# A change to a kernel

A Trainium2 kernel in raw Bass. Each change is traced through the code before it is run; then its result is given, and at the end why.

## The inputs

From the reference program:

~~~python
kernel_name = 'mk_sandwich_d2_jaxref_r8_48b1c0'
~~~

The reference program's inputs, by name, type and shape:

~~~text
L0_attn_x: float32 [2, 1024, 128]
L0_attn_mem: float32 [64, 128]
L0_attn_wq: float32 [128, 128]
L0_attn_wk: float32 [128, 128]
L0_attn_wv: float32 [128, 128]
L0_attn_wo: float32 [128, 128]
L0_attn_w1: float32 [512, 128]
L0_attn_b1: float32 [512]
L0_attn_w2: float32 [128, 512]
L0_attn_b2: float32 [128]
L0_attn_lin1: float32 [128, 128]
L0_attn_lin2: float32 [128, 128]
L0_attn_alpha: float32 []
L0_attn_theta: float32 []
L0_ffn_router_w: float32 [8, 128]
L0_ffn_Wg: float32 [8, 352, 128]
L0_ffn_Wu: float32 [8, 352, 128]
L0_ffn_Wd: float32 [8, 128, 352]
L1_attn_Wd_q_w: float32 [128, 64]
L1_attn_Wd_q_b: float32 [64]
L1_attn_Wu_q_w: float32 [64, 128]
L1_attn_Wu_q_b: float32 [128]
L1_attn_Wq_r_w: float32 [64, 128]
L1_attn_Wq_r_b: float32 [128]
L1_attn_Wk_r_w: float32 [128, 128]
L1_attn_Wk_r_b: float32 [128]
L1_attn_Wd_kv_w: float32 [128, 64]
L1_attn_Wd_kv_b: float32 [64]
L1_attn_Wu_k_w: float32 [64, 128]
L1_attn_Wu_k_b: float32 [128]
L1_attn_Wu_v_w: float32 [64, 128]
L1_attn_Wu_v_b: float32 [128]
L1_attn_Wo_w: float32 [128, 128]
L1_attn_Wo_b: float32 [128]
L1_ffn_W_r: float32 [128, 128]
L1_ffn_W_k: float32 [128, 128]
L1_ffn_W_v: float32 [128, 128]
L1_ffn_mu_r: float32 [128]
L1_ffn_mu_k: float32 [128]
~~~

## The kernel

This version passes the check below. Parts that the changes do not touch are left out, as marked.

~~~python
from contextlib import ExitStack
import numpy as np
import concourse.bass as bass
from concourse import mybir
F32 = mybir.dt.float32
BF16 = mybir.dt.bfloat16
U32 = mybir.dt.uint32
ALU = mybir.AluOpType
ACT = mybir.ActivationFunctionType
AX = mybir.AxisListType
P = 128
B, S, D = 2, 1024, 128
# ... lines 13 to 16 left out
TOK = B * S
TT = TOK // P
# ... lines 19 to 23 left out
E, TOPK, I = 8, 2, 352
NH1, DH1 = 16, 8
DC = 64
NB = 512
NJT = TOK // NB
EPS = 1e-5
PACK_A = [("woT", D), ("wqT", D), ("wkT", D), ("wvT", D), ("ident", P), ("headmask", NH0), ("b1row", HID),
          ("b2row", D), ("alpha", 1), ("theta", 1), ("b1col", HC), ("b2col", 1), ("ones", 1), ("masks", 3 * KW), ("ones3", P),
          ("w1T", HID), ("w2", HID), ("w2T", HID)]
PACK_B = [("lin1T", D), ("lin2T", D), ("routerT", E), ("expert_no", E),
          ("WgT", E * I), ("WuT", E * I), ("WdT", E * I // P * D)]
PACK_C = [("Wdown", D), ("Wuq", D), ("Wqr", D), ("Wqr_sw", D), ("Wuk", D), ("Wkr", D), ("Wkr_sw", D), ("Wuv", D),
          ("b_down", 1), ("b_uq", 1), ("b_qr", 1), ("b_qr_sw", 1), ("b_uk", 1), ("b_kr", 1), ("b_kr_sw", 1),
          ("b_uv_row", D), ("WoL1", D), ("b_o_row", D), ("cos", S), ("sin", S),
          ("W_rT", D), ("W_kT", D), ("W_vT", D), ("mu_r", 1), ("mu_k", 1)]
def offsets(pack):
    at, out = 0, {}
    for name, n in pack:
        out[name] = (at, n)
        at += n
    return out, at
class Count:
    def __init__(self, sem):
        self.sem, self.n = sem, 0
    def add(self, ins):
        self.n += 1
        ins.then_inc(self.sem, 1)
        return self.n
def build(nc, packA, packB, packC, x_in, mem, out):
    offA, nA = offsets(PACK_A)
    offB, nB = offsets(PACK_B)
    offC, nC = offsets(PACK_C)
    ctx = ExitStack()
    with ctx:
        def sb(name, shape, dt=F32, c=ctx):
            return c.enter_context(nc.sbuf_tensor(name, shape, dt))
        def sem(name):
            return ctx.enter_context(nc.semaphore(name))
        WA = sb("WA", [P, nA])
        WB = sb("WB", [P, nB])
        held = [(offA, WA), (offB, WB)]
        def w(name):
            for off, t in held:
                if name in off:
                    a, n = off[name]
                    return t[:, a:a + n]
        ident = w("ident")
        idb = sb("idb", [P, P], BF16)
        X = sb("X", [P, TT, D])
        Y = sb("Y", [P, TT, D])
        stats, mv = sb("y_stats", [P, TT, 6]), sb("y_mv", [P, TT, 2])
        epsc = sb("epsc", [P, 1])
        ps = ctx.enter_context(nc.psum_tensor("ps", [P, 8, NB], F32))
        loaded_a, loaded_b, loaded_c, loaded_x = sem("loaded_a"), sem("loaded_b"), sem("loaded_c"), sem("loaded_x")
        y_summed, y_stats_done = sem("y_summed"), sem("y_stats_done")
        norm_sems = {n: sem("rn_" + n) for n in (*NORM_SEMS, "xn_scalar", "xn_vector")}
        def y_statistics(k):
            return RowStatistics(stats, mv, y_summed, y_stats_done, TT * k)
        def norm(number, c, banks, out=None, places=None):
            return ResidualNorm(nc, c, norm_sems, ident, ps, X, Y, y_statistics(number), epsc, number, banks, out, places)
# ... lines 84 to 97 stand in the diff
    for t in range(tiles):
        dve.wait_ge(chain.sem, last - tiles + 1 + t)
        n = chain.add(dve.bn_aggr(mv[:, t, :], stats[:, t, :]))
    return n
class RowStatistics:
    def __init__(self, stats, mv, summed, done, base):
        self.stats, self.mv, self.summed, self.done, self.base = stats, mv, summed, done, base
    def sums(self, dve, src, j):
        for n in range(4):
            dve.bn_stats(self.stats[:, bass.ds(4 * j + n, 1), :].rearrange("p o k -> p (o k)"),
                         src[:, bass.ds(4 * j + n, 1), :].rearrange("p o k -> p (o k)")).then_inc(self.summed, 1)
    def results(self, dve, j):
        for t in range(4 * j, 4 * j + 4):
            dve.wait_ge(self.summed, self.base + t + 1)
            dve.bn_aggr(self.mv[:, t, :], self.stats[:, t, :]).then_inc(self.done, 1)
    def block(self, dve, src, j):
        self.sums(dve, src, j)
        self.results(dve, j)
    def wait_all(self, dve):
        dve.wait_ge(self.done, self.base + TT)
NORM_SEMS = {"std_ready": TT // 4, "factors": TT // 2, "std2_ready": TT // 4, "factors2": TT // 2, "xp_ready": TT, "x_summed": TT, "x_stats": TT,
             "x_ready": TT // 4, "turned": TT // 4, "evac": TT // 4, "stored": 0}
XN_BY_SCALAR = (3, 1, 3, 0)
class ResidualNorm:
    def __init__(self, nc, c, sems, ident, ps, X, Y, y_stat, epsc, number, banks, out=None, places=None):
        def sb(name, shape, dt=F32):
            return c.enter_context(nc.sbuf_tensor("r%d_" % number + name, shape, dt))
        self.sems, self.ident, self.ps, self.X, self.Y, self.epsc = sems, ident, ps, X, Y, epsc
        self.number, self.banks, self.out, self.y_stat, self.mv = number, banks, out, y_stat, y_stat.mv
        self.std, self.rstd, self.shift = sb("std", [P, TT, 1]), sb("rstd", [P, TT, 1]), sb("shift", [P, TT, 1])
        self.XP, self.XN = places or (sb("XP", [P, TT, D]), None if out is not None else sb("XN", [P, TT, D]))
        if out is None:
            self.mv2 = sb("mv2", [P, TT, 2])
            self.own = RowStatistics(sb("stats2", [P, TT, 6]), self.mv2, sems["x_summed"], sems["x_stats"], TT * number)
            self.std2, self.rstd2, self.shift2 = sb("std2", [P, TT, 1]), sb("rstd2", [P, TT, 1]), sb("shift2", [P, TT, 1])
    def at_least(self, eng, name, value):
        if name == "xn_scalar":
            base = 4 * sum(XN_BY_SCALAR[:self.number])
        elif name == "xn_vector":
            base = sum(TT - 4 * n for n in XN_BY_SCALAR[:self.number])
        else:
            base = NORM_SEMS[name] * self.number
        eng.wait_ge(self.sems[name], base + value)
    def factors(self, dve, j, src, std, rstd, shift, deviation, ready):
        g = slice(4 * j, 4 * j + 4)
        self.at_least(dve, deviation, j + 1)
        dve.reciprocal(rstd[:, g, :], std[:, g, :]).then_inc(self.sems[ready], 1)
        self.at_least(dve, ready, 2 * j + 1)
        dve.scalar_tensor_tensor(out=shift[:, g, :], in0=src[:, g, 0:1], scalar=-1.0, in1=rstd[:, g, :],
                                 op0=ALU.mult, op1=ALU.mult).then_inc(self.sems[ready], 1)
    def factors_y(self, dve, j):
        self.factors(dve, j, self.mv, self.std, self.rstd, self.shift, "std_ready", "factors")
    def factors_x(self, dve, j):
        self.factors(dve, j, self.mv2, self.std2, self.rstd2, self.shift2, "std2_ready", "factors2")
    def sum_x(self, dve, j):
        for t in range(4 * j, 4 * j + 4):
            dve.scalar_tensor_tensor(out=self.XP[:, t, :], in0=self.Y[:, t, :], scalar=self.rstd[:, t, :], in1=self.X[:, t, :],
                                     op0=ALU.mult, op1=ALU.add).then_inc(self.sems["xp_ready"], 1)
        self.at_least(dve, "xp_ready", 4 * j + 4)
        self.own.block(dve, self.XP, j)
    def sum_tile(self, dve, t):
        dve.scalar_tensor_tensor(out=self.XP[:, t, :], in0=self.Y[:, t, :], scalar=self.rstd[:, t, :], in1=self.X[:, t, :],
                                 op0=ALU.mult, op1=ALU.add).then_inc(self.sems["xp_ready"], 1)
        self.at_least(dve, "xp_ready", t + 1)
        dve.bn_stats(self.own.stats[:, t, :], self.XP[:, t, :]).then_inc(self.own.summed, 1)
    def xn_by_vector(self, dve, j):
        self.at_least(dve, "factors2", 2 * j + 2)
# ... lines 165 to 167 left out
    def vector(self, dve, begun=False):
        if not begun:
            for j in range(NJT):
                self.factors_y(dve, j)
            self.sum_x(dve, 0)
        for j in range(1, NJT):
            self.sum_x(dve, j)
            if not (begun and j == 1):
                self.factors_x(dve, j - 1)
        self.factors_x(dve, NJT - 1)
        self.xn_by_vector(dve, NJT - 1)
    def deviation_y(self, act, j):
        g = slice(4 * j, 4 * j + 4)
        act.wait_ge(self.y_stat.done, self.y_stat.base + 4 * j + 4)
        act.activation(self.std[:, g, :], self.mv[:, g, 1:2], ACT.Sqrt, bias=self.epsc[:, :]).then_inc(self.sems["std_ready"], 1)
    def deviation_x(self, act, j):
        g = slice(4 * j, 4 * j + 4)
        self.at_least(act, "x_stats", 4 * j + 4)
        act.activation(self.std2[:, g, :], self.mv2[:, g, 1:2], ACT.Sqrt, bias=self.epsc[:, :]).then_inc(self.sems["std2_ready"], 1)
# ... lines 187 to 189 left out
    def xnt_of(self, act, j, XNT):
        self.at_least(act, "turned", j + 1)
        act.activation(XNT[:, NB * j:NB * (j + 1)], self.ps[:, self.banks[j], :], ACT.Copy).then_inc(self.sems["evac"], 1)
    def scalar(self, act, XNT, after, begun=False):
        if not begun:
            for j in range(NJT):
                self.deviation_y(act, j)
            self.deviation_x(act, 0)
        for j in range(NJT):
            if j + 1 < NJT:
                self.deviation_x(act, j + 1)
                self.at_least(act, "factors2", 2 * j + 2)
                self.scaled(act, j, self.XN, self.XP, self.rstd2, self.shift2, "xn_scalar")
            if j:
                self.xnt_of(act, j - 1, XNT)
                after(j - 1)
        self.xnt_of(act, NJT - 1, XNT)
        after(NJT - 1)
    def gpsimd(self, pool):
        for j in range(NJT):
            g = slice(4 * j, 4 * j + 4)
            self.at_least(pool, "factors", 2 * j + 2)
            self.at_least(pool, "xp_ready", 4 * j + 4)
            pool.tensor_tensor(self.X[:, g, :], self.XP[:, g, :], self.shift[:, g, :].to_broadcast([P, 4, D]),
                               ALU.add).then_inc(self.sems["x_ready"], 1)
        self.at_least(pool, "x_ready", NJT)
    def turn(self, pe, j):
        for n in range(4):
            t = 4 * j + n
            if j < XN_BY_SCALAR[self.number]:
                self.at_least(pe, "xn_scalar", t + 1)
            else:
                self.at_least(pe, "xn_vector", t + 1 - 4 * XN_BY_SCALAR[self.number])
            ins = pe.transpose(self.ps[:, self.banks[j], P * n:P * (n + 1)], self.XN[:, t, :], self.ident)
        ins.then_inc(self.sems["turned"], 1)
    def last_by_scalar(self, act, j):
        self.at_least(act, "factors", 2 * j + 2)
        self.scaled(act, j, self.XP, self.Y, self.rstd, self.shift, "xp_ready")
    def last_by_vector(self, dve, j):
        self.at_least(dve, "factors", 2 * j + 2)
        for t in range(4 * j, 4 * j + 4):
            dve.tensor_scalar(self.XP[:, t, :], self.Y[:, t, :], self.rstd[:, t, :], self.shift[:, t, :], ALU.mult,
                              ALU.add).then_inc(self.sems["xn_vector"], 1)
    def last_sum(self, dve, j):
        g = slice(4 * j, 4 * j + 4)
        if j < NJT // 2:
            self.at_least(dve, "xp_ready", 4 * j + 4)
        else:
            self.at_least(dve, "xn_vector", 4 * (j - NJT // 2) + 4)
        dve.tensor_tensor(self.X[:, g, :], self.X[:, g, :], self.XP[:, g, :], ALU.add).then_inc(self.sems["x_ready"], 1)
    def store(self, sp):
        rows = self.out.rearrange("(t p) d -> p t d", p=P)
        for j in range(NJT):
            self.at_least(sp, "x_ready", j + 1)
            sp.dma_start(rows[:, 4 * j:4 * j + 4, :], self.X[:, 4 * j:4 * j + 4, :]).then_inc(self.sems["stored"], 16)
        self.at_least(sp, "stored", 16 * NJT)
def first_layer(nc, sem, w, ident, idb, ps, X, Y, n0, epsc, WA, WB, packA, packB, x_in, mem,
                loaded_a, loaded_b, loaded_x):
    SCALE = 1.0 / float(np.sqrt(DH0).astype(np.float32))
    with ExitStack() as c0:
        def sb(name, shape, dt=F32):
            return c0.enter_context(nc.sbuf_tensor(name, shape, dt))
# ... lines 252 to 256 left out
        with ExitStack() as c:
            def sbi(name, shape, dt=F32):
                return c.enter_context(nc.sbuf_tensor(name, shape, dt))
# ... lines 260 to 282 left out
            with nc.Block() as block:
# ... lines 284 to 295 left out
                def _(pool):
# ... lines 297 to 303 left out
                    pool.tensor_copy(idb[:, :], ident).then_inc(cast, 1)
# ... lines 305 to 400 left out
                def _(pe):
                    pe.wait_ge(loaded_a, 16)
                    pe.wait_ge(mem_in, 32)
                    def turn(j):
                        if j >= 2:
                            pe.wait_ge(xt_ready, j - 1)
                        for t in range(4 * j, min(4 * j + 4, T0)):
                            pe.wait_ge(xn_ready, t + 1)
                            ins = pe.transpose(ps[:, j % 2, P * (t % 4):P * (t % 4 + 1)], XN[:, t, :], ident)
# ... lines 410 to 448 left out
            with nc.Block() as block:
                @block.tensor
                def _(pe):
                    pe.wait_ge(cast, 4)
                    for s in range(T0 + 2):
                        t, g, l = s, s - 1, s - 2
                        if t < T0:
# ... lines 456 to 459 left out
                            for k in range(2):
# ... lines 461 to 463 left out
                                ins = pe.matmul(dst, idb[:, :], masks[:, m, :, :], start=False, stop=True)
# ... lines 465 to 475 left out
                        if 0 <= g < T0:
# ... lines 477 to 479 left out
                            for k in range(HC):
                                ins = pe.transpose(ps[:, HB, P * k:P * (k + 1)], H2[:, g % 2, P * k:P * (k + 1)], ident)
                            ins.then_inc(q["ht_ready"], 1)
                        if t < T0:
                            for h in range(NH0):
                                pe.wait_ge(q["p_ready"], NH0 * t + max(h + 1, 2))
                                pe.transpose(ps[:, SB[0], P * h:P * (h + 1)], Pm[:, h, 0:P], ident)
                            for h in range(NH0):
                                pe.transpose(ps[0:WIN, SB[1], P * h:P * (h + 1)], Pm[:, h, P:KW], ident).then_inc(q["pt_ready"], 1)
# ... lines 489 to 496 left out
                        if t < T0:
# ... lines 498 to 500 left out
                            pe.matmul(ps[:, OB, P:2 * P], rwide[:, :, :].rearrange("p h d -> p (h d)"), ident,
# ... lines 502 to 507 left out
                        if 0 <= g < T0:
                            pe.wait_ge(q["err_ready"], g + 1)
                            pe.transpose(ps[:, EB, P:2 * P], err[:, :], ident).then_inc(q["errt_psum"], 1)
# ... lines 511 to 626 left out
        updated_mlp(nc, sem, w, ident, ps, XT, OT, dzsum, errsum, G1, G2, Y, n0, loaded_b)
def updated_mlp(nc, sem, w, ident, ps, XT, OT, dzsum, errsum, G1, G2, Y, n0, loaded_b):
    y_stat = n0.y_stat
    with ExitStack() as c:
        def sb(name, shape, dt=F32):
            return c.enter_context(nc.sbuf_tensor("um_" + name, shape, dt))
# ... lines 633 to 650 left out
        with nc.Block() as block:
            @block.vector
            def _(dve):
# ... lines 654 to 674 left out
                for j in range(NJ):
# ... lines 676 to 692 left out
                    if j:
                        dve.wait_ge(y_ready, j)
                        y_stat.block(dve, Y, j - 1)
                for j in range(NJ - 1):
                    n0.factors_y(dve, j)
                n0.sum_x(dve, 0)
                dve.wait_ge(y_ready, NJ)
                y_stat.block(dve, Y, NJ - 1)
                n0.factors_x(dve, 0)
                n0.factors_y(dve, NJ - 1)
                n0.at_least(dve, "factors", 2 * NJ)
                n0.at_least(dve, "factors2", 2)
            @block.tensor
            def _(pe):
# ... lines 707 to 711 left out
                for k in range(HC):
                    ins = pe.transpose(ps[:, 1, P * k:P * (k + 1)], g2s[:, P * k:P * (k + 1)], ident)
# ... lines 714 to 727 left out
                for j in range(NJ):
# ... lines 729 to 746 left out
                    for n in range(4):
                        ins = pe.transpose(ps[:, 6, P * n:P * (n + 1)], mg[:, P * n:P * (n + 1)], ident)
# ... lines 749 to 752 left out
            def _(act):
                def y_of(j):
                    act.wait_ge(turned, j + 1)
                    act.activation(Y[:, 4 * j:4 * j + 4, :], ps[:, 6, :].rearrange("p (t d) -> p t d", d=D), ACT.Copy,
# ... lines 757 to 775 left out
                for j in range(NJ - 1):
                    n0.deviation_y(act, j)
                y_of(NJ - 1)
                n0.deviation_x(act, 0)
                n0.deviation_y(act, NJ - 1)
# ... lines 781 to 785 left out
def experts(nc, sem, w, ident, ps, XNT, Y, n0, n1, y_stat, loaded_b, WC, packC, loaded_c):
    with ExitStack() as c:
        def sb(name, shape, dt=F32):
            return c.enter_context(nc.sbuf_tensor("ex_" + name, shape, dt))
# ... lines 790 to 820 left out
        with nc.Block() as block:
            @block.tensor
            def _(pe):
                def logits(j):
                    n0.at_least(pe, "evac", j + 1)
                    wait(pe, lt_out, j)
                    pe.matmul(ps[0:E, TB, :], w("routerT"), XNT[:, NB * j:NB * (j + 1)], start=True, stop=True).then_inc(lt_ready, 1)
                def turn_logits(j):
                    pe.wait_ge(lt_out, j + 1)
                    for t in range(4 * j, 4 * j + 4):
                        ins = pe.transpose(ps[:, YB, E * t:E * (t + 1)], LT[:, P * t:P * (t + 1)], ident[0:E, 0:E])
                    if j == NJT - 1:
                        ins.then_inc(logits_ready, 1)
                pe.wait_ge(loaded_b, 16)
                for j in range(NJT):
# ... lines 836 to 840 left out
                turn_logits(NJT - 2)
                logits(NJT - 1)
                turn_logits(NJT - 1)
                def gate_up(i, ch):
                    n = NC * i + ch
                    x = XNT[:, bass.ds(NB * i, NB)]
# ... lines 847 to 856 left out
                def turn(i):
# ... lines 858 to 861 left out
                    for n in range(4):
                        ins = pe.transpose(ps[:, TB, P * n:P * (n + 1)], yT[:, P * n:P * (n + 1)], ident)
                    ins.then_inc(turned, 1)
                def body(i, first):
                    for ch in range(NC):
                        gate_up(i, ch)
                        if ch == 1 and first:
                            pe.wait_ge(comb_ready, 1)
                            pe.transpose(ps[:, TB, 0:P], COMB[:, :, :].rearrange("p t e -> p (t e)"), ident).then_inc(ct_psum, 1)
# ... lines 871 to 884 left out
            def _(act):
# ... lines 886 to 888 left out
                n0.scalar(act, XNT, lambda j: logits_out(j - 1) if j else None, begun=True)
                logits_out(NJT - 1)
# ... lines 891 to 898 left out
                def y_of(i):
                    wait(act, turned, i + 1)
                    act.activation(Y[:, bass.ds(4 * i, 4), :], ps[:, TB, :].rearrange("p (t d) -> p t d", d=D),
                                   ACT.Copy).then_inc(y_out, 1)
                def body(i, first, last):
                    for ch in range(NC):
# ... lines 905 to 912 left out
                        if last and ch == 8:
                            for j in range(NJ - 1):
                                n1.deviation_y(act, j)
                        if last and ch == 18:
                            for j in range(NJ - 1):
                                n1.deviation_x(act, j)
                        if last and ch == NC - 1:
                            n1.at_least(act, "factors2", 2)
                            n1.scaled(act, 0, n1.XN, n1.XP, n1.rstd2, n1.shift2, "xn_scalar")
# ... lines 922 to 942 left out
            def _(dve):
                n0.vector(dve, begun=True)
# ... lines 945 to 967 left out
                def body(i, first, last):
                    for ch in range(NC):
# ... lines 970 to 973 left out
                            e, a, b = rest
                            wait(dve, silu_ready, n + 1)
                            wait(dve, cb_ready, 16 * (E * i + e + 1))
                            dve.tensor_tensor(cw[a:b, ch % 2, :], sg[a:b, ch % 2, :], CB[a:b, e, :], ALU.mult).then_inc(mixed, 1)
                            wait(dve, mixed, mixed_count(i, ch))
                        wait(dve, gu_ready, n + 1)
                        wait(dve, down_done, n - 1)
                        dve.tensor_tensor(h[:, ch % 2, :], cw[:, ch % 2, :], ps[:, UB + ch % 4, :], ALU.mult).then_inc(h_ready, 1)
                        if ch == 7 and not first:
                            wait(dve, y_out, i)
                            y_stat.sums(dve, Y, i - 1)
                            if last:
                                for j in range(NJ - 1):
                                    y_stat.results(dve, j)
                        if last and ch == 10:
                            for j in range(NJ - 1):
                                n1.factors_y(dve, j)
                        if last and 11 <= ch < 11 + 2 * (NJ - 1):
                            n1.sum_tile(dve, 2 * (ch - 11))
                            n1.sum_tile(dve, 2 * (ch - 11) + 1)
                        if last and ch == 17:
                            for j in range(NJ - 1):
                                n1.own.results(dve, j)
                        if last and ch == 19:
                            for j in range(NJ - 1):
                                n1.factors_x(dve, j)
                body(0, True, False)
                with dve.Fori(1, NJ - 1) as i:
                    body(i, False, False)
                body(NJ - 1, False, True)
                n1.xn_by_vector(dve, 1)
                n1.xn_by_vector(dve, 2)
                dve.wait_ge(y_out, NJ)
                y_stat.block(dve, Y, NJ - 1)
                y_stat.wait_all(dve)
            @block.sync
            def _(sp):
                sp.dma_start(WC[:, :], packC).then_inc(loaded_c, 16)
                sp.wait_ge(ct_out, 1)
                def comb_of(j):
                    sp.dma_start(comb[j, :, :, :].rearrange("e t p -> t e p"), combT[4 * E * j:4 * E * (j + 1), :]).then_inc(comb_out, 16)
                comb_of(0)
                sp.wait_ge(comb_out, 16)
                def body(i):
                    for e in range(E):
                        wait(sp, cb_ready, 16 * (E * i + e))
                        wait(sp, h_ready, NC * (i - 1) + last_chunk(e) + 1)
                        src = comb[bass.ds(i, 1), e, :, :].rearrange("o t p -> (o t p)")
                        sp.dma_start(CB[:, e, :], src.partition_broadcast(P)).then_inc(cb_ready, 16)
                for i in range(NJ):
                    body(i)
                    if i == 0:
                        for j in range(1, NJ):
# ... lines 1027 to 1033 stand in the diff
    NR, MR = 9 * DH1, 96
    KR = MR + 3
    NQ = 3
    with ExitStack() as c0:
        def sb(name, shape, dt=F32):
            return c0.enter_context(nc.sbuf_tensor("sa_" + name, shape, dt))
        VA = sb("VA", [P, NG, KC, 4, DH1 + 1])
        ATT = ATT[:, :, :].rearrange("p (b q) (g f) -> p b q g f", b=B, g=4)
        parts_q = nc.dram_tensor("parts_q", [3, NG * DH1, 4 * S], BF16, kind="Internal").ap()
        parts_k = nc.dram_tensor("parts_k", [3, NG * DH1, 4 * S], BF16, kind="Internal").ap()
        QS, KS = sb("QS", [P, NQ, 4, S], BF16), sb("KS", [P, NQ, 4, S], BF16)
        SPL = sb("SPL", [P, 2, 2, 3, NB], BF16)
        rows_set, parts_out = sem("sa_rows_set"), (sem("sa_parts_out0"), sem("sa_parts_out1"))
        VG = sb("VG", [P, KC, 4, 32])
        MS = sb("MS", [P, 2, KC, KR], BF16)
        stacked, st_ready, zeroed = sem("sa_stacked"), sem("sm_st_ready"), sem("sm_zeroed")
        NSTACK = 2 * 3
        IT = 4 * KC + 4
        def stack_rows(pool, n):
            for k, (dst, a, b, value) in enumerate(((QS, 64, MR, 0.0), (KS, 64, MR, 0.0), (KS, MR, KR, 1.0))):
                pool.wait_ge(rows_set, 1 + 3 * n + k)
                pool.memset(dst[a:b, n, :, :], value).then_inc(rows_set, 1)
        def stack(sp, g):
            wait(sp, stacked, 16 * NSTACK * g)
            if not (isinstance(g, int) and g < NQ):
                sp.wait_ge(st_ready, 2 * (IT * (g - NQ + 1) + 3))
            for i in range(3):
                rows = slice(3 * DH1 * i, 3 * DH1 * (i + 1))
                q_i = parts_q[i, bass.ds(DH1 * g, DH1), :].unsqueeze(0).to_broadcast([3, DH1, 4 * S])
                for dst, src in ((QS, q_i), (KS, parts_k[:, bass.ds(DH1 * g, DH1), :])):
                    sp.dma_start(dst[rows, bass.ds(g % NQ, 1), :, :].rearrange("r o h n -> r (o h n)"), src).then_inc(stacked, 16)
        with ExitStack() as c:
            def sbi(name, shape, dt=F32):
                return c.enter_context(nc.sbuf_tensor("sp_" + name, shape, dt))
            CT = sbi("CT", [P, 2, NB])
            r1, r2, r3 = (sbi(n, [P, NB]) for n in ("r1", "r2", "r3"))
            qk, rest = sbi("qk", [P, 2, NB]), sbi("rest", [P, 2, NB])
            ct_psum, ct_ready, q_psum, k_psum, v_psum, q_read, k_read, v_read, dve_done = (
                sem("sp_" + n) for n in "ct_psum ct_ready q_psum k_psum v_psum q_read k_read v_read dve_done".split())
            qk_ready, first_part, rest_ready, second_part, split = (
                sem("sp_" + n) for n in "qk_ready first_part rest_ready second_part split".split())
            NJ = TOK // NB
            with nc.Block() as block:
                @block.gpsimd
                def _(pool):
                    n1.gpsimd(pool)
                    pool.memset(VA[:, :, :, :, DH1:DH1 + 1], 1.0).then_inc(rows_set, 1)
                    stack_rows(pool, 0)
                    pool.wait_ge(rows_set, 4)
                    pool.memset(VG[:, :, :, :], 0.0).then_inc(zeroed, 1)
                    pool.memset(MS[:, :, :, :], 0.0).then_inc(zeroed, 1)
                    def third_part(u):
                        pool.wait_ge(second_part, u + 1)
# ... lines 1087 to 1099 left out
                def _(pe):
                    def down(j):
                        wait(pe, ct_ready, j)
                        pe.matmul(ps[:, 0, :], w("Wdown"), XNT[:, NB * j:NB * (j + 1)], start=True, stop=True).then_inc(ct_psum, 1)
                    pe.wait_ge(loaded_c, 16)
                    for j in range(NJT - 1):
                        n1.turn(pe, j)
                    n1.at_least(pe, "evac", 1)
                    down(0)
                    n1.at_least(pe, "evac", 2)
                    for j in range(NJ):
                        x, ct = XNT[:, NB * j:NB * (j + 1)], CT[:, j % 2, :]
# ... lines 1112 to 1118 left out
                        if j == 0:
                            n1.turn(pe, 3)
                            n1.at_least(pe, "evac", 3)
# ... lines 1122 to 1124 left out
                        if j == 0:
                            n1.at_least(pe, "evac", 4)
                        pe.matmul(ps[:, 4, :], w("Wuk"), ct, start=True, stop=True).then_inc(k_psum, 1)
                        wait(pe, v_read, 4 * j)
                        for n in range(4):
                            pe.matmul(ps[:, 7, P * n:P * (n + 1)], CT[:, j % 2, P * n:P * (n + 1)], w("Wuv"), start=True, stop=False)
                            ins = pe.matmul(ps[:, 7, P * n:P * (n + 1)], ident, w("b_uv_row"), start=False, stop=True)
                        ins.then_inc(v_psum, 1)
                @block.scalar
                def _(act):
# ... lines 1135 to 1138 left out
                    n1.deviation_y(act, NJT - 1)
                    for j in range(NJT - 1):
                        n1.xnt_of(act, j, XNT)
                    compressed(0)
                    n1.deviation_x(act, NJT - 1)
                    compressed(1)
                    n1.xnt_of(act, NJT - 1, XNT)
# ... lines 1146 to 1164 left out
                def _(dve):
                    chain = Count(dve_done)
                    n1.factors_y(dve, NJT - 1)
                    n1.sum_x(dve, NJT - 1)
                    n1.factors_x(dve, NJT - 1)
                    n1.xn_by_vector(dve, NJT - 1)
# ... lines 1171 to 1204 left out
        OU = XNT[:, 0:S]
# ... lines 1206 to 1254 left out
        with nc.Block() as block:
# ... lines 1256 to 1278 left out
            def _(pe):
# ... lines 1280 to 1289 left out
                def maxima_rows(g, h, at, k=0, last=False):
                    wait(pe, ms_ready, 4 * g + h + 1)
                    for n in range(2):
                        wait_for_bank(pe, k, n, at, last)
                        for qt in range(4 * n, 4 * n + 4):
                            ins = pe.matmul(ps[0:KR, first_bank(k, last) + n, P * (qt % 4):P * (qt % 4 + 1)], MS[:, h % 2, qt, :], idb[:, :],
# ... lines 1296 to 1317 left out
                def turn(g, n):
                    wait(pe, ou_ready, 2 * g + n + 1)
                    for qt in range(4):
                        ins = pe.transpose(ps[:, PV + n, P * qt:P * (qt + 1)], OU[:, NB * n + P * qt:NB * n + P * (qt + 1)], ident)
# ... lines 1322 to 1386 left out
            def _(dve):
# ... lines 1388 to 1405 left out
                    dve.wait_ge(small_done, base + 4)
                    dve.tensor_tensor(MS[:, par, :, MR + 2:MR + 3], R1[:, :].unsqueeze(2), MS[:, par, :, MR + 1:MR + 2],
                                      ALU.subtract).then_inc(ms_ready, 1)
                def divide(g, n):
                    wait(dve, turned, 2 * g + n + 1)
                    sums = ps[:, PV + n, :].rearrange("p (q h d) -> p q h d", h=4, d=32)
                    rd = RD[:, 4 * n:4 * n + 4, :].unsqueeze(3)
                    dve.reciprocal(rd, sums[:, :, :, DH1:DH1 + 1]).then_inc(rd_ready, 1)
                    dve.wait_ge(rd_ready, 4 * g + 2 * n + 1)
                    dve.tensor_tensor(ATT[:, bass.ds(g // 4, 1), 4 * n:4 * n + 4, bass.ds(g % 4, 1), :].rearrange("p o q r (h d) -> p (o q r) h d", h=4),
                                      sums[:, :, :, 0:DH1], rd.to_broadcast([P, 4, 4, DH1]), ALU.mult).then_inc(rd_ready, 1)
                def body(g, first, last):
                    for x in range(SLOTS):
                        if not last:
                            row_maxima(g + 1, x)
                            if x % KC == KC - 1:
                                split_maxima(g + 1, x // KC)
                        if x in (4, 5) and not first:
                            divide(g - 1, x - 4)
                for x in range(SLOTS):
                    row_maxima(0, x)
                    if x % KC == KC - 1:
                        split_maxima(0, x // KC)
                body(0, True, False)
                with dve.Fori(1, NG - 1) as g:
                    body(g, False, False)
                body(NG - 1, False, True)
                for n in range(2):
                    divide(NG - 1, n)
                dve.wait_ge(rd_ready, 4 * NG)
        attT = XNT[:, S:2 * S].rearrange("p (j t d) -> p j t d", j=2, d=P)
        t_ready, t_out, o_ready, y_ready = sem("so_t_ready"), sem("so_t_out"), sem("so_o_ready"), sem("so_y_ready")
        with nc.Block() as block:
            @block.tensor
            def _(pe):
                def turn(j):
                    wait(pe, t_out, j - 1)
                    for n in range(4):
                        b, qt = (4 * j + n) // KC, (4 * j + n) % KC
                        ins = pe.transpose(ps[:, j % 2, P * n:P * (n + 1)], ATT[:, b, qt, :, :].rearrange("p g f -> p (g f)"), ident)
                    ins.then_inc(t_ready, 1)
                turn(0)
                for j in range(TT // 4):
                    if j + 1 < TT // 4:
                        turn(j + 1)
                    pe.wait_ge(t_out, j + 1)
                    wait(pe, y_ready, j - 1)
                    for n in range(4):
                        ins = pe.matmul(ps[:, 2 + j % 2, P * n:P * (n + 1)], attT[:, j % 2, n, :], w("WoL1"), start=True, stop=True)
                    ins.then_inc(o_ready, 1)
            @block.scalar
            def _(act):
                for j in range(TT // 4):
# ... lines 1459 to 1464 stand in the diff
                    dve.wait_ge(o_ready, j + 1)
# ... lines 1466 to 1479 stand in the diff
        xr, xk = sb("xr", [P, TOK]), sb("xk", [P, TOK])
        r, kr, ka, o = sb("r", [P, 2, NB]), sb("kr", [P, 2, NB]), sb("ka", [P, 2, NB]), sb("o", [P, 2, NB])
        one_minus, shifted, zero, mixed = sem("cm_one_minus"), sem("cm_shifted"), sem("cm_zero"), sem("cm_mixed")
        rk_ready, r_out, k_out, ka_ready, v_ready, o_ready, turned, y_ready = (
            sem("cm_" + n) for n in "rk_ready r_out k_out ka_ready v_ready o_ready turned y_ready".split())
        with nc.Block() as block:
            @block.vector
            def _(dve):
                dve.tensor_scalar(om[:, 0:1], w("mu_r"), -1.0, 1.0, ALU.mult, ALU.add).then_inc(one_minus, 1)
                dve.tensor_scalar(om[:, 1:2], w("mu_k"), -1.0, 1.0, ALU.mult, ALU.add).then_inc(one_minus, 1)
                dve.wait_ge(zero, 4)
                def mix(j):
                    cols = slice(NB * j, NB * (j + 1))
                    for n, (mu, p, x) in enumerate((("mu_r", pr, xr), ("mu_k", pk, xk))):
# ... lines 1494 to 1500 stand in the diff
                    dve.wait_ge(k_out, j + 1)
                    wait(dve, v_ready, j - 1)
                    dve.tensor_tensor(ka[:, j % 2, :], kr[:, j % 2, :], kr[:, j % 2, :], ALU.mult).then_inc(ka_ready, 1)
                    if j == 0:
                        mix(NJ - 1)
                    dve.wait_ge(v_ready, j + 1)
                    dve.wait_ge(r_out, j + 1)
                    wait(dve, turned, j - 1)
                    dve.tensor_tensor(o[:, j % 2, :], r[:, j % 2, :], ps[:, 4 + j % 2, :], ALU.mult).then_inc(o_ready, 1)
                    if j >= 2:
                        dve.wait_ge(y_ready, j - 1)
                        y_stat.block(dve, Y, j - 2)
                n3.at_least(dve, "x_ready", 0)
                dve.wait_ge(y_ready, 3)
                y_stat.block(dve, Y, 2)
                n3.factors_y(dve, 0)
                n3.factors_y(dve, 1)
                dve.wait_ge(y_ready, 4)
                y_stat.block(dve, Y, 3)
                n3.factors_y(dve, 2)
                n3.last_by_vector(dve, 2)
                n3.last_sum(dve, 0)
                n3.factors_y(dve, 3)
                n3.last_by_vector(dve, 3)
                for j in range(1, NJ):
                    n3.last_sum(dve, j)
            @block.gpsimd
            def _(pool):
                for b in range(B):
                    for dst in (pr, pk):
                        pool.memset(dst[:, S * b:S * b + 1], 0.0).then_inc(zero, 1)
                n2.gpsimd(pool)
            @block.tensor
            def _(pe):
                def rk(j):
                    pe.wait_ge(mixed, 2 * (j + 1))
                    wait(pe, r_out, j - 1)
                    wait(pe, k_out, j - 1)
                    pe.matmul(ps[:, j % 2, :], w("W_rT"), xr[:, NB * j:NB * (j + 1)], start=True, stop=True)
                    pe.matmul(ps[:, 2 + j % 2, :], w("W_kT"), xk[:, NB * j:NB * (j + 1)], start=True, stop=True).then_inc(rk_ready, 1)
                for j in range(NJT):
                    n2.turn(pe, j)
                rk(0)
                def turn(j):
                    pe.wait_ge(o_ready, j + 1)
                    wait(pe, y_ready, j - 1)
                    for n in range(4):
                        ins = pe.transpose(ps[:, 6 + j % 2, P * n:P * (n + 1)], o[:, j % 2, P * n:P * (n + 1)], ident)
                    ins.then_inc(turned, 1)
                for j in range(NJ):
                    if j + 1 < NJ:
                        rk(j + 1)
                    pe.wait_ge(ka_ready, j + 1)
                    wait(pe, o_ready, j - 1)
                    pe.matmul(ps[:, 4 + j % 2, :], w("W_vT"), ka[:, j % 2, :], start=True, stop=True).then_inc(v_ready, 1)
                    if j:
                        turn(j - 1)
                turn(NJ - 1)
            @block.scalar
            def _(act):
                def shift(j):
                    first = 1 if j % (S // NB) == 0 else 0
                    n2.at_least(act, "evac", j + 1)
                    for n, dst in enumerate((pr, pk)):
                        act.activation(dst[:, NB * j + first:NB * (j + 1)], XNT[:, NB * j + first - 1:NB * (j + 1) - 1], ACT.Copy,
                                       scale=om[:, n:n + 1]).then_inc(shifted, 1)
                def y_of(j):
                    act.wait_ge(turned, j + 1)
# ... lines 1569 to 1575 stand in the diff
                    act.activation(kr[:, j % 2, :], ps[:, 2 + j % 2, :], ACT.Relu).then_inc(k_out, 1)
                    wait(act, o_ready, j - 1)
                    act.activation(r[:, j % 2, :], ps[:, j % 2, :], ACT.Sigmoid).then_inc(r_out, 1)
                    if j:
                        y_of(j - 1)
                n3.deviation_y(act, 0)
                n3.deviation_y(act, 1)
                y_of(NJ - 1)
                n3.deviation_y(act, 2)
                n3.last_by_scalar(act, 0)
                n3.deviation_y(act, 3)
                n3.last_by_scalar(act, 1)
            @block.sync
            def _(sp):
                n3.store(sp)
def _packed(pack, parts):
    cols = []
    for name, n in pack:
        a = np.asarray(parts[name])
        full = np.zeros((P, n), np.float32)
        full[:a.shape[0], :] = a.reshape(a.shape[0], n)
        cols.append(full)
    return np.ascontiguousarray(np.concatenate(cols, axis=1))
def _layout(x):
    def col(v):
        return np.asarray(v).reshape(-1, 1)
    def rows(v, n=P):
        return np.broadcast_to(np.asarray(v).reshape(1, -1), (n, np.asarray(v).size))
    def low(a):
        return np.concatenate([a, np.zeros((P - a.shape[0], a.shape[1]), a.dtype)], 0)
    def high(a):
        return np.concatenate([np.zeros((P - a.shape[0], a.shape[1]), a.dtype), a], 0)
    g = {k: np.asarray(v) for k, v in x.items()}
    pair = np.arange(D) ^ 1
    b1row = np.zeros((P, HID), np.float32)
    b1row[[0, 32, 64]] = g["L0_attn_b1"]
    masks, ones3 = _constants()
    a = {
        "masks": masks, "ones3": ones3,
        "woT": g["L0_attn_wo"].T, "wqT": g["L0_attn_wq"].T, "wkT": g["L0_attn_wk"].T, "wvT": g["L0_attn_wv"].T,
        "ident": np.eye(P, dtype=np.float32),
        "headmask": (np.arange(P)[:, None] // DH0 == np.arange(NH0)).astype(np.float32),
        "b1row": b1row, "b2row": rows(g["L0_attn_b2"]), "alpha": rows(g["L0_attn_alpha"]), "theta": rows(g["L0_attn_theta"]),
        "b1col": g["L0_attn_b1"].reshape(HC, P).T, "b2col": col(g["L0_attn_b2"]), "ones": np.ones((P, 1), np.float32),
        "w1T": g["L0_attn_w1"].T, "w2": g["L0_attn_w2"],
        "w2T": g["L0_attn_w2"].T.reshape(HC, P, D).transpose(1, 0, 2).reshape(P, HID),
    }
    b = {
        "lin1T": g["L0_attn_lin1"].T, "lin2T": g["L0_attn_lin2"].T, "routerT": g["L0_ffn_router_w"].T,
        "expert_no": rows(np.arange(E, dtype=np.float32)),
        "WgT": g["L0_ffn_Wg"].transpose(2, 0, 1).reshape(D, E * I), "WuT": g["L0_ffn_Wu"].transpose(2, 0, 1).reshape(D, E * I),
        "WdT": g["L0_ffn_Wd"].transpose(0, 2, 1).reshape(E * I // P, P, D).transpose(1, 0, 2).reshape(P, E * I // P * D),
    }
# ... lines 1629 to 1668 left out
~~~

## The check

Each version is built for the chip and then run in the instruction-level simulator with its race detector on. The run must end, and the outputs must be finite and agree with the reference within bounds. A version can fail by a data race, a semaphore race, a deadlock, NaN or inf, wrong values, a read of memory that it has not written, or a refusal by the build. The simulator fills memory that was never written with NaN and refuses most reads of bytes that still belong to an earlier tile.

## Change 1, to the kernel above

~~~diff
--- before.py
+++ after.py
@@ -84,14 +84,15 @@
         ATT = sb("ATT", [P, TT, D])
         n0 = norm(0, ctx, (0, 1, 2, 3), places=(Y, ATT))
         n1 = norm(1, ctx, (7, 6, 5, 4), places=(Y, ATT))
+        n2 = norm(2, ctx, (4, 5, 6, 7), places=(Y, ATT))
         first_layer(nc, sem, w, ident, idb, ps, X, Y, n0, epsc, WA, WB, packA, packB, x_in, mem,
                     loaded_a, loaded_b, loaded_x)
         WC = sb("WC", [P, nC])
         held.append((offC, WC))
         XNT = sb("XNT", [P, TOK])
         experts(nc, sem, w, ident, ps, XNT, Y, n0, n1, y_statistics(1), loaded_b, WC, packC, loaded_c)
-        second_attention(nc, sem, w, ident, idb, ps, XNT, Y, ATT, n1, y_statistics(2), loaded_c)
-        channel_mix(nc, sem, w, ident, ps, XNT, Y, norm, y_statistics(3), out)
+        second_attention(nc, sem, w, ident, idb, ps, XNT, Y, ATT, n1, n2, loaded_c)
+        channel_mix(nc, sem, w, ident, ps, XNT, Y, n2, norm, y_statistics(3), out)
 def norm_statistics(dve, chain, src, tiles, stats, mv):
     for t in range(tiles):
         last = chain.add(dve.bn_stats(stats[:, t, :], src[:, t, :]))
@@ -1027,7 +1028,7 @@
                             comb_of(j)
                         sp.wait_ge(comb_out, 16 * NJ)
                 sp.wait_ge(cb_ready, 16 * E * NJ)
-def second_attention(nc, sem, w, ident, idb, ps, XNT, Y, ATT, n1, y_stat, loaded_c):
+def second_attention(nc, sem, w, ident, idb, ps, XNT, Y, ATT, n1, n2, loaded_c):
     NG = B * NH1 // 4
     KC = S // P
     SCALE = 1.0 / float(np.sqrt(np.float32(NH1 + DC + DC)))
@@ -1459,6 +1460,9 @@
                     act.wait_ge(t_ready, j + 1)
                     wait(act, o_ready, j - 1)
                     act.activation(attT[:, j % 2, :, :], ps[:, j % 2, :].rearrange("p (t d) -> p t d", d=P), ACT.Copy).then_inc(t_out, 1)
+                for j in range(NJT):
+                    n2.deviation_y(act, j)
+                n2.deviation_x(act, 0)
             @block.vector
             def _(dve):
                 for j in range(TT // 4):
@@ -1466,14 +1470,17 @@
                     dve.tensor_tensor(Y[:, 4 * j:4 * j + 4, :], ps[:, 2 + j % 2, :].rearrange("p (t d) -> p t d", d=D),
                                       w("b_o_row").unsqueeze(1).to_broadcast([P, 4, D]), ALU.add).then_inc(y_ready, 1)
                     dve.wait_ge(y_ready, j + 1)
-                    y_stat.block(dve, Y, j)
-                y_stat.wait_all(dve)
-def channel_mix(nc, sem, w, ident, ps, XNT, Y, norm, y_stat, out):
+                    n2.y_stat.block(dve, Y, j)
+                for j in range(NJT):
+                    n2.factors_y(dve, j)
+                n2.sum_x(dve, 0)
+                n2.factors_x(dve, 0)
+                n2.at_least(dve, "factors2", 2)
+def channel_mix(nc, sem, w, ident, ps, XNT, Y, n2, norm, y_stat, out):
     NJ = TOK // NB
     with ExitStack() as c:
         def sb(name, shape, dt=F32):
             return c.enter_context(nc.sbuf_tensor("cm_" + name, shape, dt))
-        n2 = norm(2, c, (4, 5, 6, 7))
         n3 = norm(3, c, None, out)
         om = sb("om", [P, 2])
         pr, pk = sb("pr", [P, TOK]), sb("pk", [P, TOK])
@@ -1494,7 +1501,7 @@
                         dve.wait_ge(shifted, 2 * j + n + 1)
                         dve.scalar_tensor_tensor(out=x[:, cols], in0=XNT[:, cols], scalar=w(mu), in1=p[:, cols],
                                                  op0=ALU.mult, op1=ALU.add).then_inc(mixed, 1)
-                n2.vector(dve)
+                n2.vector(dve, begun=True)
                 for j in range(NJ - 1):
                     mix(j)
                 for j in range(NJ):
@@ -1569,7 +1576,7 @@
                     act.activation(Y[:, 4 * j:4 * j + 4, :], ps[:, 6 + j % 2, :].rearrange("p (t d) -> p t d", d=D),
                                    ACT.Copy).then_inc(y_ready, 1)
                 act.wait_ge(one_minus, 2)
-                n2.scalar(act, XNT, shift)
+                n2.scalar(act, XNT, shift, begun=True)
                 for j in range(NJ):
                     act.wait_ge(rk_ready, j + 1)
                     wait(act, ka_ready, j - 1)
~~~

### Trace

1. Hunks, in order.
   - Top level: `n2 = norm(2, ctx, (4, 5, 6, 7), places=(Y, ATT))`. So `n2.XP` is `Y` and `n2.XN` is `ATT`; small r2_ tensors move to the outer context, and the calls pass `n2`.
   - `second_attention`: signature only.
   - Its last block, scalar: four `n2.deviation_y`, then `n2.deviation_x(act, 0)` (mv, std, std2, std_ready, std2_ready).
   - Its last block, vector: `n2.y_stat.block` replaces `y_stat.block`. Then come four `factors_y`, `sum_x(dve, 0)`, `factors_x(dve, 0)` and a wait on factors2; `wait_all` goes.
   - `channel_mix`: loses its own `n2`, whose XP and XN were private. `n2.vector` and `n2.scalar` get `begun=True`.

2. Names and space. `norm(2, ...)` appears once, so r2_ names do not collide. `places` supplies XP and XN; `out` is None, so mv2, stats2, std2, rstd2 and shift2 exist. New outer bytes per partition: std, rstd, shift, std2, rstd2, shift2 at 64 each give 384, mv2 gives 128 and stats2 gives 384, 896 in all. `channel_mix` gives up two 8192-byte tensors. The peak cannot be totalled from the printed lines, and the growth is small.

3. Can the tail of the attention block deadlock? The act loop finishes all four t_out before `deviation_y(act, 0)`, which waits `y_stat.base + 4` = 36 on y_stats_done. DVE makes that from `n2.y_stat.block(dve, Y, 0)`, needing only o_ready 1. `factors_y(0)` waits std_ready 8 + 1, which act gives. `sum_x(0)` gives xp_ready 32 + 4 and x_stats 32 + 4. `deviation_x(act, 0)` waits exactly 36 there, then gives std2_ready 9, which `factors_x(0)` awaits. The chain is acyclic and ends.

4. Do the begun paths cover each group once? In `vector`, j=1 does `sum_x(1)` and skips `factors_x(0)`, already done; j=2 gives `factors_x(1)`, j=3 `factors_x(2)`, and then `factors_x(3)` follows. In `scalar`, j=0 begins with `deviation_x(1)`, and group 0's deviation is done earlier. Counts for number 2 come out as 8 factors, 8 factors2 and 16 xp_ready, so n3's bases hold.

5. In-place use inside DVE. `sum_x(0)` reads `self.Y[:, t, :]` and writes `self.XP[:, t, :]`, the same bytes, elementwise at equal offsets. Y was waited for by `dve.wait_ge(y_ready, j + 1)`. The bn_stats that read it were waited for by `dve.wait_ge(self.summed, self.base + t + 1)`. rstd of group 0 is covered by the `2 * j + 1` wait inside `factors`. The removed `wait_all` guarded mv; act's `deviation_y` waits `y_stat.done`, and `factors_y` waits std_ready, which replaces it.

6. ATT as XN. The PE reads ATT in the attention output block, through `turn`. `n2.scaled` and `xn_by_vector` write it in the next block. Within the block the last transposes give t_ready, which act awaits before t_out; PE's matmul and then o_ready follow, and DVE reaches `factors_x` after all four. The reads therefore precede the writes by semaphores as well.

7. Y now has more readers in `channel_mix`. Which are ordered before the new values that `y_of` puts there? The writer is `act.activation(Y[:, 4 * j:4 * j + 4, :], ps[:, 6 + j % 2, :]...)`, preceded only by `act.wait_ge(turned, j + 1)`. Readers of XP = Y are `sum_x` and its bn_stats (DVE), `scaled` for groups 0 to 2 (act), `xn_by_vector` for group 3 (DVE), and `n2.gpsimd` (Pool).
   - DVE's bn_stats and `sum_x` lead to x_stats, which act awaits in `deviation_x`.
   - `xn_by_vector(3)` increments xn_vector; PE's `n2.turn(pe, 3)` awaits it, and act's `xnt_of(3)` awaits that norm's turned. Ordered.
   - act's own `scaled` precedes `y_of` on a strict FIFO queue. The results also go through xn_scalar, PE's turn and `xnt_of`, so completion is covered.

8. Pool's reads. Pool runs four memsets, then for each j waits factors 2j+2 and xp_ready 4j+4, executes `pool.tensor_tensor(self.X[:, g, :], self.XP[:, g, :], ...)` and increments x_ready. For j=0 it reads Y tiles 0 to 3; for j=3, tiles 12 to 15. Its completion shows only in x_ready, values 9 to 12 for n2.

9. Who awaits x_ready before `y_of`? Tracing back from `y_of(0)`, run by act in trip j=1: turned 1 comes from PE's `turn(0)`, which waits o_ready 1. DVE's o(0) waits v_ready 1 and r_out 1. v_ready needs ka_ready 1; that needs k_out 1, then rk_ready, then mixed 2, then shifted, then evac. None is a Pool increment. `dve.wait_ge(zero, 4)` concerns the memsets before `n2.gpsimd`. The added final wait in `gpsimd`, on x_ready NJT, holds only Pool.

10. The one DVE wait is `n3.at_least(dve, "x_ready", 0)`, base 4 * 3 = 12. It stands after DVE's whole `for j in range(NJ)` loop.
    - `y_of(0)` needs o(0), trip 0.
    - `y_of(1)`, the middle case, needs o(1).
    - `y_of(3)` needs turned 4, hence o(3), issued in trip 3, still ahead of that wait.

    All four writes can therefore start with nothing saying Pool has read Y. The old `n2` had a private XP, so Pool did not read Y at all; the reuse creates this pair of accesses. No left-out line lies on this path: the printed file and diff give these engine programs in full.

11. Could time alone close it? Pool's first add may start at once, and `y_of(0)` comes far later, so values may well be right. But the engines run independently and, as the Trainium skill's architecture page says, synchronise only through semaphores; lateness orders nothing. No block barrier lies between either, since both are in one `nc.Block()`. The suspicion stands.

12. X itself: Pool writes X group j after xp_ready 4j+4, so `sum_x(j)` has read it. n3's use of X in `last_sum` follows the x_ready 12 wait, and shift is not rewritten. No second fault.

13. Weighing: counts, deadlock, names and ATT hold. The unordered pair is Pool's read of Y in `n2.gpsimd` against act's write of Y in `y_of`, present for every group whatever the schedule. The race detector is expected to report it as a data race, first for tiles 0 to 3.

Verdict before the run: it fails with a data race (chance of passing: 5 in 100).

### Result

The version failed with a data race.

~~~text
RaceCondition: Single-core race (core 0)
WRITE(Y) without proper synchronization with prior op READ(Y) which is Pool instruction #194, but this WRITE is only synchronized with Pool instructions through #193.
Prior Instruction I-9329 :  PL TensorTensor wait:S[rn_xp_ready]>=36 out=[dt.float32@X_set:[[2048, 128], [1, 512]]] in=[dt.float32@Y_set:[[2048, 128], [1, 512]], dt.float32@r2_shift_set:[[16, 128], [1, 4], [0, 128]]] op=AluOpType.add  update:S[rn_x_ready]++1
Current Instruction I-9473 : ACT Activation wait:S[cm_turned]>=1 out=[dt.float32@Y_set:[[2048, 128], [1, 512]]] in=[dt.float32@ps_set+3072:[[4096, 128], [1, 512]], 0, 1, 0] func=ActivationFunctionType.Copy  update:S[cm_y_ready]++1
~~~

## Trying a fix

Steps 8 to 10 found this: Pool #194, waiting rn_xp_ready 36, is group 0's read of Y, and ACT's write waits only cm_turned 1. ACT must await all four Pool adds, rn_x_ready 12. One wait ahead of its loop covers every `y_of`.

~~~diff
--- before.py
+++ after.py
@@ -1578,4 +1578,5 @@
                 act.wait_ge(one_minus, 2)
                 n2.scalar(act, XNT, shift, begun=True)
+                n2.at_least(act, "x_ready", NJT)
                 for j in range(NJ):
                     act.wait_ge(rk_ready, j + 1)
~~~

The wait asks for 4 * 2 + 4 = 12, so every Pool read of Y has completed before any `y_of`. Pool needs only factors 24 and xp_ready 48, which DVE gives without ACT's later loop, so no cycle appears. The later x_ready increments come from DVE's `last_sum`, after its own wait for 12, so they are ordered after the counted ones. No space changes. A second hidden fault is the remaining risk, and it looks small. Chance of passing: 93 in 100.

The patched version passed the check.

The pass confirms that ordering ACT behind Pool's adds closes the race and deadlocks nothing; the patched version was not run on a chip. It cures the fault but adds more order than needed. "ACT must await all four Pool adds" is true only of `y_of(3)`; `y_of(0)` needs 9. The wait also holds every Relu and Sigmoid of the loop behind Pool's last add. With `n2.at_least(act, "x_ready", j + 1)` inside `y_of`, each write would wait only for its own group's add and those before it, and the Relu and Sigmoid of trips 0 and 1 would not be held.

## Why change 1 failed

The rule is the one on the Trainium skill's architecture page: engines synchronise only through semaphores, and unsynced access to the same memory is a real hazard. Before the change the same `y_of` lines were safe because `n2` had a private `XP`. A chip could thus put new `Y` into `X`, though Pool probably finishes well before; not run.

The trace in hindsight. The forecast before the run was right, by the real cause. Steps 8 to 10 decided it.

Step 10 is false in "give these engine programs in full" and "No left-out line lies on this path". The body of `scaled`, all but the first line of the body of `xn_by_vector`, and the helper `wait` are not printed, and `scaled` lies on the path from `evac` back through `xn_scalar`. Step 7 leaned on the same unseen bodies for the increments. Step 9 is false in calling the final wait in `gpsimd` added: `self.at_least(pool, "x_ready", NJT)` stands in the passing kernel, and the change does not touch it.

The message settles that no unseen line orders Pool's first add before the first `y_of`. The recounted bases (32, 8, 12), the 896 bytes and `x_ready` 9 to 12 hold.

To carry over. When a private scratch buffer is replaced by a shared one, list every engine that reads or writes it, Pool included. For each later write that conflicts, find a semaphore order that starts at the earlier access's own completion, whether by one wait, by a chain of waits through other engines or by a barrier.
